# A change to a kernel

A Trainium2 kernel in raw Bass. Each change is traced through the code before it is run; then its result is given, and at the end why.

## The inputs

From the reference program:

~~~python
kernel_name = 'mk_cond_seq_d2_seqx_r4_d7c5d6'
~~~

The reference program's inputs, by name, type and shape:

~~~text
x: float32 [64, 64, 512]
itok_B_17_1546: int32 [64]
itok_B_1_2: int32 [64]
_lenS: int32 [64]
L0_cond_Wq: float32 [512, 512]
L0_cond_Wk: float32 [512, 512]
L0_cond_Wv: float32 [512, 512]
L0_cond_Wp: float32 [512, 512]
L0_cond_bp: float32 [512]
L0_cond_cW1: float32 [512, 2048]
L0_cond_cb1: float32 [2048]
L0_cond_cW2: float32 [2048, 512]
L0_cond_cb2: float32 [512]
L0_cond_mW1: float32 [1024, 2048]
L0_cond_mb1: float32 [2048]
L0_cond_mW2: float32 [2048, 512]
L0_cond_mb2: float32 [512]
L1_cond_W_down: float32 [3, 512, 256]
L1_cond_b_down: float32 [3, 256]
L1_cond_W_up: float32 [3, 256, 512]
L1_cond_b_up: float32 [3, 512]
L1_cond_gamma: float32 [3, 512]
L1_cond_beta: float32 [3, 512]
~~~

## The kernel

This version passes the check below. Parts that the changes do not touch are left out, as marked.

~~~python
from contextlib import ExitStack
import concourse.bass as bass
from concourse import mybir
P = 128
F32 = mybir.dt.float32
F32R = mybir.dt.float32r
I32 = mybir.dt.int32
ALU = mybir.AluOpType
ACT = mybir.ActivationFunctionType
AX_X = mybir.AxisListType.X
B, S, D = 64, 64, 512
H = 4 * D
# ... lines 13 to 16 left out
DC = D // P
JH = H // P
NP = TOK // P
# ... lines 20 to 45 left out
def program(nc, xT, xk, w1c, w1m, w2c, w2m, wqT, wkT, wvT, wp, bias, target, role,
# ... lines 47 to 51 left out
    with ctx:
# ... lines 53 to 77 left out
        pe_ = sb("p_exp", [P, P])
# ... lines 79 to 96 left out
            before = sb("before", [B, B], on=sorting)
# ... lines 98 to 200 left out
        s_mm, s_sum, mx_s, nmx_s, exp_s = sem("scores_mm"), sem("scores_summed"), sem("row_max"), sem("neg_max"), sem("exp_done")
        rinv_s, pn_s = sem("row_inverse"), sem("p_normalised")
# ... lines 203 to 473 left out
        def _(act):
# ... lines 475 to 494 left out
                    act.wait_ge(wa_out, DC if i < DC else 2 * DC)
                    src = wr[:, i, :] if i < DC else h1_tile[:, OB[i - DC], :]
                else:
                    k = i % 6
                    act.wait_ge(wa_in[k], 16 * (2 * s - 1 + i // 6 if k < 2 else s))
                    src = wr[:, k, :]
                ring_hi(ring_a(s, i), src, slice(0, D))
            def split_q(Q, k):
                cols = width(Q // NQ)
                if k in (0, 4, 5):
                    act.wait_ge(raw_in, raw_done(Q))
                else:
                    act.wait_ge(sums_s, 4 * Q + {1: 2, 2: 1, 3: 3, 6: 4}[k])
                ring_hi(ring_q(Q, k), wr[:, FORM[k], cols], cols)
            def split_next(Q, k):
                s, r = divmod(Q, 2 * NQ)
                if r < 2 * NQ - 1:
                    split_q(Q + 1, k)
                elif s + 1 < NS:
                    split_a(s + 1, k)
            def split_w2(Q, j):
                act.wait_ge(w2_loaded[j], 16 * (Q + 1))
                if Q and j == 0:
                    act.wait_ge(t2_half, Q)
                elif Q:
                    act.wait_ge(t2_mm, 4 * Q)
                nc.scalar.copy(w2_hi[:, j, :], w2_st[:, j, :]).then_inc(w2_hi_s, 1)
            def copy_p1(Q):
                act.wait_ge(prod[P1], Q + 1)
                nc.scalar.copy(pc[:, Q % 2, :], GB[Q // NQ % 2][0][:]).then_inc(p1_s, 1)
            def gelu(Q, which):
                gi = 4 * Q + which
                g, q = divmod(Q, NQ)
                if q == 0 and which in (C11, C21):
                    act.wait_ge(form_lo, NF * (g + 1))
                if q == 0 and g % 2 == 0 and g:
                    act.wait_ge(*((z2_stored, 8 * g) if which in (C11, C21) else (z1_stored, 8 * g)))
                if gi >= 2:
                    act.wait_ge(hlo_s, gi - 1)
                if which == C11:
                    act.wait_ge(prod[P2], Q + 1)
                else:
                    act.wait_ge(sum_s, 5 * Q + {C22: 3, C21: 4, C12: 5}[which])
                if Q:
                    act.wait_ge(*((t1_mm, Q) if which in (C11, C21) else (t2_mm, 4 * Q)))
                bias = bcol((MB1 if g % 2 else CB1) + q + (NQ if which in (C21, C22) else 0))
                src = hidden_src(Q, which)
                nc.scalar.activation(hidden_dst(which)[0], src, ACT.Gelu, bias=bias)
                nc.scalar.activation(half_f32(gi), src, ACT.Gelu, bias=bias).then_inc(gelu_s, 1)
            def form(g, i):
                s = g // 2
                if i in DIFF:
                    act.wait_ge(diff_s, 8 * g + DIFF[i] + 1)
                elif i in (4, 8):
                    n = 2 if i == 4 else 4
                    act.wait_ge(*((part_s, 4 * (2 * NQ * s + NQ - 1) + n) if g % 2 else (f2_s, DC * s + n)))
                else:
                    act.wait_ge(c1_s, DC * s + i + 1)
                nc.scalar.copy(forms[g % 2][:, i, 0, :], place(i)).then_inc(form_hi, 1)
            def quad(Q):
                q = Q % NQ
                if q:
                    for j in range(2):
                        split_w2(Q - 1, j)
                    copy_p1(Q)
                split_q(Q, P3)
                if q:
                    gelu(Q - 1, C22)
                    gelu(Q - 1, C12)
                for k in range(3):
                    split_next(Q, k)
                gelu(Q, C11)
                split_next(Q, 3)
                gelu(Q, C21)
                split_next(Q, 4)
                split_next(Q, 5)
            def tail(Q):
                for j in range(2):
                    split_w2(Q, j)
                gelu(Q, C22)
                gelu(Q, C12)
            def softmax(m):
                act.wait_ge(nmx_s, m + 1)
                for k in range(2):
                    r = slice(k * S, (k + 1) * S)
                    ins = nc.scalar.activation(pe_[r, r], s_sb[r, :], ACT.Exp, bias=nmx[r, :], scale=SCALE,
                                               accum_out=rs[r, :])
                ins.then_inc(exp_s, 1)
            def normalise_p(m):
                act.wait_ge(rinv_s, m + 1)
                nc.scalar.activation(pn[:], pe_[:], ACT.Copy, scale=rinv[:, 0:1]).then_inc(pn_s, 1)
            def split_xk(m):
                act.wait_ge(xk_loaded[m % 2], 16 * (m // 2 + 1))
                if m:
                    act.wait_ge(y_mm, 2 * m)
                nc.scalar.copy(xk_hi[:], xk_st[:, m % 2, :]).then_inc(xk_hi_s, 1)
            def split_pt(m):
                act.wait_ge(pt_mm, m + 1)
                nc.scalar.copy(pt_hl[:, 0], pt_part(s_bank(m))).then_inc(pt_hi_s, 1)
            def split_y(m, h):
                p = m % NP
                act.wait_ge(y_mm, m * 2 + h + 1)
                nc.scalar.copy(ys[m // NP % 2][:, 0, 2 * h:2 * h + 2, p * P:(p + 1) * P],
                               y_parts(v_bank(m, h))[:, :, 0]).then_inc(y_hi_s, 1)
            def query(s, i):
                act.wait_ge(proj_mm, 4 * DC * s + i + 1)
                nc.scalar.copy(ts[i // DC][:, 0, i % DC, :], Y[i % 2][:]).then_inc(t_hi_s, 1)
            def attended1(s, j):
                act.wait_ge(proj_mm, 4 * DC * s + 2 * DC + j + 1)
                if s and j == 0:
                    act.wait_ge(z1_ready, DC * s)
                    act.wait_ge(hlo_s, 8 * NQ * s)
                if s and j == 2:
                    act.wait_ge(z2_s, DC * s)
                bias = bcol(BP + OB[j])
                nc.scalar.activation(a_form[:, j, 0, :], Y[j % 2][:], ACT.Identity, bias=bias).then_inc(form_hi, 1)
                nc.scalar.activation(f1[:, OB[j], :], Y[j % 2][:], ACT.Identity, bias=bias).then_inc(f1_s, 1)
            def attended2(s, j):
                act.wait_ge(proj_mm, 4 * DC * s + 3 * DC + j + 1)
                if s and j == 0:
                    act.wait_ge(z2_ready, DC * s)
                nc.scalar.activation(f2[:, OB[j], :], Y[j][:], ACT.Identity, bias=bcol(BP + OB[j])).then_inc(f2_s, 1)
            def attention(s):
                m0, Q = 2 * NP * s, 2 * NQ * s
                for c in range(DC):
                    query(s, c)
                    if c == 1:
                        split_x(2 * s + 1)
                softmax(m0)
                normalise_p(m0)
# ... lines 625 to 650 stand in the diff
                    if p in (4, 5):
                        split_q(Q, p - 4)
                attended2(s, 0)
                split_q(Q, 2)
                attended2(s, 1)
                for i in (4, 5, 6):
                    form(2 * s, i)
                attended2(s, 2)
                split_q(Q, 3)
                split_q(Q, 4)
                form(2 * s, 7)
                attended2(s, 3)
                for i in range(8, 11):
                    form(2 * s, i)
                split_q(Q, 5)
                copy_p1(Q)
                for i in range(11, NF):
                    form(2 * s, i)
            def stage_c(s):
                for q in range(NQ):
                    quad(2 * NQ * s + q)
                Q = 2 * NQ * s + NQ
                tail(Q - 1)
                for i in range(9):
                    form(2 * s + 1, i)
                copy_p1(Q)
                for i in range(9, NF):
                    form(2 * s + 1, i)
            def stage_m(s):
                for q in range(NQ, 2 * NQ):
                    quad(2 * NQ * s + q)
                tail(2 * NQ * s + 2 * NQ - 1)
            def split_l1():
                act.wait_ge(prod[P3], 2 * NQ * NS)
                for load, w in ((0, wd_hi), (1, wu_hi)):
                    act.wait_ge(l1_loaded[load], 16)
                    for j in range(R):
                        nc.scalar.copy(w[:, j].rearrange("p k n -> p (k n)"), l1_st[:, j, :]).then_inc(l1_hi, 1)
            def split_z(n, u):
                if isinstance(n, int) and n < 2:
                    act.wait_ge(l1_lo, 2 * R)
                    act.wait_ge(bu_loaded, 16 * R)
                    act.wait_ge(sorted_s, 3)
                slot = u % 4
                act.wait_ge(zl[slot], (n - slot) * 8 + 32)
                src = zs[:, slot].rearrange("p k c s -> p c k s")
                nc.scalar.copy(z_hi[:, u % 2].rearrange("p c (k s) -> p c k s", k=2), src).then_inc(zh_s, 1)
                r = act.value_load(role_t[0:1, bass.ds(n, 1)], min_val=0, max_val=R - 1)
                for c in range(DC):
                    ins = nc.scalar.activation(zf[:, slot, c, :].rearrange("p (k s) -> p k s", k=2), src[:, c],
                                               ACT.Identity, bias=bucol[:, bass.ds(r, 1), c])
                ins.then_inc(zf_s, 1)
            split_x(0)
            for j in (1, 3):
                act.wait_ge(wa_mm, j + 1)
                nc.scalar.copy(wr[:, 0:DC, j * P:(j + 1) * P],
                               X[j][:].rearrange("p (j n) -> p j n", j=DC)).then_inc(wa_out, 1)
            for i in range(DC):
                split_a(0, i)
            for j in (1, 3):
                act.wait_ge(wa_mm, DC + j + 1)
                nc.scalar.copy(h1_tile[:, :, j * P:(j + 1) * P],
                               Y[j][:].rearrange("p (j n) -> p j n", j=DC)).then_inc(wa_out, 1)
            for i in (4, 5):
                split_a(0, i)
            act.wait_ge(zero_p, 1)
            act.wait_ge(const_in, 32)
            for s in range(NS):
                attention(s)
                if s == 0:
                    act.wait_ge(row_in, 2 * R * 16)
                    act.wait_ge(sorted_s, 3)
                    act.wait_ge(wa_stored[1], 16)
                stage_c(s)
                stage_m(s)
                if s + 1 < NS:
                    split_x(2 * s + 2)
            split_l1()
            for n in range(2):
                split_z(n, n)
# ... lines 731 to 749 left out
        def _(dve):
# ... lines 751 to 980 left out
                for j in range(2):
                    split_w2(Q, j)
                hidden_lo(Q, C22)
                hidden_lo(Q, C12)
            def row_max(m):
                dve.wait_ge(s_mm, m + 1)
                parts = s_parts(s_bank(m)).rearrange("p h n -> p n h")
                for k in range(2):
                    r = slice(k * S, (k + 1) * S)
                    ins = nc.vector.reduce_sum(s_sb[r, :], parts[r, r, :], AX_X)
                ins.then_inc(s_sum, 1)
                dve.wait_ge(s_sum, m + 1)
                nc.vector.reduce_max(mx[:], s_sb[:], AX_X).then_inc(mx_s, 1)
                dve.wait_ge(mx_s, m + 1)
                nc.vector.tensor_scalar(nmx[:], mx[:], -SCALE, None, ALU.mult).then_inc(nmx_s, 1)
            def inverse(m):
                dve.wait_ge(exp_s, m + 1)
                nc.vector.reciprocal(rinv[:], rs[:]).then_inc(rinv_s, 1)
            def split_xk(m):
                dve.wait_ge(xk_hi_s, m + 1)
                nc.vector.tensor_tensor(xk_lo[:], xk_st[:, m % 2, :], f32(xk_hi[:]),
                                        ALU.subtract).then_inc(xk_lo_s, 1)
            def split_pt(m):
                dve.wait_ge(pt_hi_s, m + 1)
                nc.vector.tensor_tensor(pt_hl[:, 1], pt_part(s_bank(m)), f32(pt_hl[:, 0]),
                                        ALU.subtract).then_inc(pt_lo_s, 1)
            def split_y(m):
                p = m % NP
                y = ys[m // NP % 2]
                for h in range(2):
                    part_ = (slice(None), slice(2 * h, 2 * h + 2), slice(p * P, (p + 1) * P))
                    dve.wait_ge(y_hi_s, m * 2 + h + 1)
                    nc.vector.tensor_tensor(y[:, 1][part_], y_parts(v_bank(m, h))[:, :, 0], f32(y[:, 0][part_]),
                                            ALU.subtract).then_inc(y_rest, 1)
                for h in range(2):
                    part_ = (slice(None), slice(2 * h, 2 * h + 2), slice(p * P, (p + 1) * P))
                    dve.wait_ge(y_rest, m * 2 + h + 1)
                    nc.vector.tensor_tensor(y[:, 1][part_], y_parts(v_bank(m, h))[:, :, 1], f32(y[:, 1][part_]),
                                            ALU.add).then_inc(y_lo_s, 1)
            def query(s, i):
                dve.wait_ge(t_hi_s, 2 * DC * s + i + 1)
                t = ts[i // DC]
                nc.vector.tensor_tensor(t[:, 1, i % DC, :], Y[i % 2][:], f32(t[:, 0, i % DC, :]),
                                        ALU.subtract).then_inc(t_lo_s, 1)
            def attended1(s, j):
                dve.wait_ge(form_hi, 2 * NF * s + j + 1)
                dve.wait_ge(f1_s, DC * s + j + 1)
                nc.vector.scalar_tensor_tensor(out=a_form[:, j, 1, :], in0=Y[j % 2][:], scalar=bcol(BP + OB[j]),
                                               in1=f32(a_form[:, j, 0, :]), op0=ALU.add,
                                               op1=ALU.subtract).then_inc(form_lo, 1)
            def rest(s, c):
                if c == 0:
                    dve.wait_ge(zr_in, 16 * (s + 1))
                    dve.wait_ge(zc_in, 16 * (s + 1))
                nc.vector.tensor_tensor(zr[:, c, :], zr[:, c, :], zc[:, c, :], ALU.add).then_inc(rest_s, 1)
            def z1_sum(s, c):
                dve.wait_ge(t1_mm, 2 * NQ * (s + 1))
                dve.wait_ge(rest_s, DC * s + c + 1)
                nc.vector.scalar_tensor_tensor(out=zr[:, c, :], in0=TB[1][c][:], scalar=bcol(MB2 + c),
                                               in1=zr[:, c, :], op0=ALU.add, op1=ALU.add).then_inc(z1_s, 1)
            def z1_clip(s, c):
                if c == 0:
                    dve.wait_ge(t2_mm, 8 * NQ * (s + 1))
                dve.wait_ge(z1_s, DC * s + c + 1)
                nc.vector.tensor_scalar(zb1[:, :, c, :], batches(zr[:, c, :]), 0.0, 1.0,
                                        ALU.max, ALU.min).then_inc(z1_ready, 1)
            def z2_sum(s, c):
                if c == 0:
                    dve.wait_ge(zc2_in, 16 * (s + 1))
                dve.wait_ge(part_s, 8 * NQ * (s + 1))
                nc.vector.tensor_tensor(f2[:, c, :], f2[:, c, :], zc[:, c, :], ALU.add).then_inc(z2_s, 1)
            def z2_clip(s, c):
                dve.wait_ge(z2_s, DC * s + c + 1)
                nc.vector.tensor_scalar(zb2[:, :, c, :], batches(f2[:, c, :]), 0.0, 1.0,
                                        ALU.max, ALU.min).then_inc(z2_ready, 1)
            def attention(s):
                m0, Q, g = 2 * NP * s, 2 * NQ * s, 2 * s
                for c in range(DC):
                    query(s, c)
                    if c:
# ... lines 1061 to 1089 stand in the diff
                    if p == 3:
# ... lines 1091 to 1101 stand in the diff
                difference(g, 6)
                form(g, 5)
                difference(g, 7)
                form(g, 6)
                split_q(Q, 3)
                split_q(Q, 4)
                form(g, 7)
                difference(g, 9)
                form(g, 8)
                difference(g, 10)
                form(g, 9)
                difference(g, 11)
                form(g, 10)
                split_q(Q, 5)
                difference(g, 12)
                form(g, 11)
                difference(g, 13)
                form(g, 12)
                form(g, 13)
            def stage_c(s):
                for q in range(NQ):
                    quad(2 * NQ * s + q)
                Q, g = 2 * NQ * s + NQ - 1, 2 * s + 1
                tail(Q)
                for i in range(DC):
                    cms1(s, i)
                for i in range(DC):
                    form(g, i)
                for i in range(DC):
                    part(Q, i)
                difference(g, 5)
                form(g, 4)
                difference(g, 6)
                form(g, 5)
                difference(g, 7)
                form(g, 6)
                difference(g, 9)
                form(g, 7)
                form(g, 8)
                difference(g, 10)
                form(g, 9)
                difference(g, 11)
                form(g, 10)
                difference(g, 12)
                form(g, 11)
                difference(g, 13)
                form(g, 12)
                form(g, 13)
            def stage_m(s):
                for q in range(NQ, 2 * NQ):
                    quad(2 * NQ * s + q)
                tail(2 * NQ * s + 2 * NQ - 1)
            def split_l1(load):
                w_hi, w_lo = ((wd_hi, wd_lo), (wu_hi, wu_lo))[load]
                for r in range(R):
                    dve.wait_ge(l1_hi, R * load + r + 1)
                    nc.vector.tensor_tensor(w_lo[:, r].rearrange("p k n -> p (k n)"), l1_st[:, r, :],
                                            f32(w_hi[:, r]).rearrange("p k n -> p (k n)"),
                                            ALU.subtract).then_inc(l1_lo, 1)
            def split_z(n, u):
                dve.wait_ge(zh_s, n + 1)
                pair = (slice(None), u % 2)
                nc.vector.tensor_tensor(z_lo[pair].rearrange("p c (k s) -> p c k s", k=2),
                                        zs[:, u % 4].rearrange("p k c s -> p c k s"),
                                        f32(z_hi[pair]).rearrange("p c (k s) -> p c k s", k=2),
                                        ALU.subtract).then_inc(zl_s, 1)
            sort_groups()
            for j in (0, 2):
                dve.wait_ge(wa_mm, j + 1)
                nc.vector.tensor_copy(wr[:, 0:DC, j * P:(j + 1) * P],
                                      X[j][:].rearrange("p (j n) -> p j n", j=DC)).then_inc(wa_out, 1)
            for c in range(DC):
                split_x(0, c)
            for i in range(DC):
                split_a(0, i)
            sort_halves()
            sort_slots()
            for j in (0, 2):
                dve.wait_ge(wa_mm, DC + j + 1)
                nc.vector.tensor_copy(h1_tile[:, :, j * P:(j + 1) * P],
# ... lines 1182 to 1252 left out
            for c in range(DC):
                z2_sum(s, c)
            unit(2, 2, True, True, False)
            for c in range(DC):
                z2_clip(s, c)
# ... lines 1258 to 1273 left out
        def _(pe):
# ... lines 1275 to 1312 left out
            def query(s, i, ks=range(DC)):
                if ks[0] == 0:
                    if s == 0 and i < 2:
                        pe.wait_ge(wa_out, 2 * DC)
                    elif i < 2:
                        pe.wait_ge(part_s, 8 * NQ * s - 3 + i)
                    else:
                        pe.wait_ge(t_lo_s, 2 * DC * s + i - 1)
                    pe.wait_ge(x_lo_s, 2 * DC * s + DC * (i // DC + 1))
                project(Y[i % 2], ring_a(s, i % DC), xs[i // DC], ks)
            def attended1(s, j, ks=range(DC)):
                if ks[0] == 0:
                    if j < 2:
                        pe.wait_ge(t_lo_s, 2 * DC * s + 2 * DC - 1 + j)
                    else:
                        pe.wait_ge(form_lo, 2 * NF * s + j - 1)
                        pe.wait_ge(f1_s, DC * s + j - 1)
                m = 2 * NP * s + NP
                project(Y[j % 2], ring_a(s, DC + j), y1, ks, lambda k: pe.wait_ge(y_lo_s, 2 * m - (k < 2)))
# ... lines 1332 to 1355 left out
            def turn_p(m):
                pe.wait_ge(pn_s, m + 1)
# ... lines 1358 to 1370 left out
            def attention(s):
                m0 = 2 * NP * s
                for c in range(DC):
                    query(s, c)
                scores(m0)
                query(s, DC)
                scores(m0 + 1)
                for p in range(NP):
                    m = m0 + p
                    turn_p(m)
                    for c, k in query2_step(p):
                        query(s, DC + c, (k,))
# ... lines 1383 to 1387 left out
                for p in range(NP, 2 * NP):
                    m, j = m0 + p, p - NP
                    if p == NP:
                        attended1(s, j)
                    turn_p(m)
                    if NP < p < 2 * NP - 1:
                        attended1(s, j)
                    if p + 2 < 2 * NP:
                        scores(m + 2)
                    if p == 2 * NP - 1:
                        attended1(s, j, (0, 1))
                    values(m)
                attended1(s, DC - 1, (2, 3))
# ... lines 1401 to 1621 left out
~~~

## The check

Each version is built for the chip and then run in the instruction-level simulator with its race detector on. The run must end, and the outputs must be finite and agree with the reference within bounds. A version can fail by a data race, a semaphore race, a deadlock, NaN or inf, wrong values, a read of memory that it has not written, or a refusal by the build. The simulator fills memory that was never written with NaN and refuses most reads of bytes that still belong to an earlier tile.

## Change 1, to the kernel above

~~~diff
--- before.py
+++ after.py
@@ -625,26 +625,26 @@
                 query(s, DC)
                 for p in range(2 * NP):
                     m = m0 + p
+                    split_xk(m)
                     if p == NP:
-                        attended1(s, 0)
-                    split_xk(m)
+                        softmax(m + 1)
                     split_pt(m)
+                    if p + 1 < 2 * NP and p not in (NP - 1, NP):
+                        softmax(m + 1)
                     if p and p != NP:
                         for h in range(2):
                             split_y(m - 1, h)
-                    if p == NP - 1:
+                    if p + 1 < 2 * NP and p != NP - 1:
+                        normalise_p(m + 1)
+                    if 0 < p < NP:
                         query(s, DC + p)
+                    if p in (NP - 1, 2 * NP - 1):
                         for h in range(2):
                             split_y(m, h)
-                    if p + 1 < 2 * NP:
+                    if p == NP - 1:
                         softmax(m + 1)
                         normalise_p(m + 1)
-                    if 0 < p < NP - 1:
-                        query(s, DC + p)
-                    if p > NP:
-                        if p == 2 * NP - 1:
-                            for h in range(2):
-                                split_y(m, h)
+                    if p >= NP:
                         attended1(s, p - NP)
                     if p in (0, 2):
                         split_a(s, 6 + p // 2)
@@ -1061,29 +1061,31 @@
                         split_x(2 * s + 1, c - 1)
                     if s:
                         z1_clip(s - 1, c)
+                        z2_sum(s - 1, c)
                 split_x(2 * s + 1, DC - 1)
                 row_max(m0)
                 inverse(m0)
                 query(s, DC)
                 for p in range(2 * NP):
                     m = m0 + p
+                    if p + 1 < 2 * NP and p != NP - 1:
+                        row_max(m + 1)
+                    split_xk(m)
                     if p == NP:
-                        attended1(s, 0)
-                    split_xk(m)
+                        inverse(m + 1)
                     split_pt(m)
+                    if p + 1 < 2 * NP and p not in (NP - 1, NP):
+                        inverse(m + 1)
                     if p and p != NP:
                         split_y(m - 1)
+                    if 0 < p < NP:
+                        query(s, DC + p)
+                    if p in (NP - 1, 2 * NP - 1):
+                        split_y(m)
                     if p == NP - 1:
-                        query(s, DC + p)
-                        split_y(m)
-                    if p + 1 < 2 * NP:
                         row_max(m + 1)
                         inverse(m + 1)
-                    if 0 < p < NP - 1:
-                        query(s, DC + p)
-                    if p > NP:
-                        if p == 2 * NP - 1:
-                            split_y(m)
+                    if p >= NP:
                         attended1(s, p - NP)
                     if p in (0, 2):
                         split_a(s, 6 + p // 2)
@@ -1091,11 +1093,8 @@
                         weight_sums(Q)
                     if p in (4, 5):
                         split_q(Q, p - 4)
-                    if s and p in (1, 2):
-                        z2_sum(s - 1, 2 * p - 2)
-                        z2_sum(s - 1, 2 * p - 1)
-                    if s and p in (3, 4, 5, 6):
-                        z2_clip(s - 1, p - 3)
+                    if s and p in (1, 2, 4, 5):
+                        z2_clip(s - 1, (1, 2, 4, 5).index(p))
                 split_q(Q, 2)
                 difference(g, 5)
                 form(g, 4)
~~~

### Trace

**Step 1. The hunks, in order.**
- ACT `attention`, loop over p: `attended1(s, 0)` moves from the head of trip NP to its tail. `softmax(m + 1)` moves up, before `split_y`, except in trip NP-1, and in trip NP before `split_pt`. `normalise_p(m + 1)` follows `split_y(m - 1)`, except in trip NP-1. Touches `pe_`, `s_sb`, `nmx`, `rs`, `rinv`, `pn`, `pt_hl`; `exp_s`, `pn_s`, `form_hi`, `f1_s`.
- DVE `attention`, head: `z2_sum(s - 1, c)` joins `z1_clip` in the c loop. Touches `f2`, `zc`, `z2_s`, `zc2_in`, `part_s`.
- DVE loop: `row_max(m + 1)` moves to the head of a trip, `inverse(m + 1)` goes around `split_pt(m)`, `attended1(s, 0)` moves late. Touches the score banks, `s_sb`, `mx`, `nmx`, `rinv`.
- DVE tail: the old `z2_sum` calls go; `z2_clip` runs at p = 1, 2, 4, 5 instead of 3 to 6.

**Step 2. The new orders by hand.** `NP` and `TOK` are partly out of sight, but DC = 512/128 = 4, and `query(s, DC + p)` with `attended1(s, p - NP)` fits NP = 4. With m0 = 0:
- ACT: softmax0, norm0, query4. p0: xk0, pt0, softmax1, norm1. p1: xk1, pt1, softmax2, y0, norm2, query5. p2: xk2, pt2, softmax3, y1, norm3, query6. p3: xk3, pt3, y2, query7, y3, softmax4, norm4. p4: xk4, softmax5, pt4, norm5, att0. p5: xk5, pt5, softmax6, y4, norm6, att1. p6: the same with softmax7, y5, norm7, att2. p7: xk7, pt7, y6, y7, att3.
- DVE: rowmax0, inv0, query4. p0: rowmax1, xk0, pt0, inv1. p1: rowmax2, xk1, pt1, inv2, y0, query5. p3: xk3, pt3, y2, query7, y3, rowmax4, inv4. p4: rowmax5, xk4, inv5, pt4, att0. p7: xk7, pt7, y6, y7, att3.

Each of softmax, normalise, row_max, inverse, split_y and query appears once per index, in ascending order on both engines.

**Step 3. Can `row_max(m + 1)` overwrite `s_sb` or `nmx` while `softmax(m)` reads them?** On DVE, `inverse(m)` always stands earlier, with `dve.wait_ge(exp_s, m + 1)`. At p = 4, rowmax5 follows inv4, which waited for `exp_s` 5. Closed by that wait.

**Step 4. Can `softmax(m + 1)` spoil `rs` under `inverse(m)`, or `pe_` under `normalise_p(m)`?** On ACT, `normalise_p(m)` precedes `softmax(m + 1)` in every trip, and its `act.wait_ge(rinv_s, m + 1)` means that the reciprocal has read `rs`. The `pe_` read and the next write are on ACT, which the Trainium skill's TensorE page calls strict FIFO. In addition, softmax(m+1) waits for `nmx_s`.

**Step 5. Can `inverse(m + 1)` overwrite `rinv` under `normalise_p(m)`?** It waits `exp_s` m+2. That increment comes from softmax(m+1), which is queued behind normalise(m) on ACT. The relation is present in every trip, p = 4 included: inv5 waits for softmax5, behind norm4.

**Step 6. `pn` has one copy.** `normalise_p(m + 1)` must follow PE's transpose of P(m). The trip that looks dangerous is p = 4, where softmax5 passes pt4. However, norm5 still stands after pt4, whose `act.wait_ge(pt_mm, m + 1)` shows that the transpose is done. softmax5 writes only `pe_` and `rs`; `turn_p` begins with `pe.wait_ge(pn_s, m + 1)`, which is a wait on `pn`'s writer. Its operand line is left out.

**Step 7. `pt_hl` and `xk_hi` against `values(m - 1)`.** `split_xk(m)` still precedes `split_pt(m)` and waits `y_mm` 2m. Thus pt4 is behind `y_mm` 8. Unchanged.

**Step 8. PSUM: does DVE's `row_max(m + 1)` now meet PE or ACT in one bank?** It may run beside `turn_p(m)` and ACT's `split_pt(m)`, which use `s_bank(m)`. The Trainium skill's PSUM page makes any two engines in one bank and quadrant a collision, so s_bank(m+1) must be a different bank. The body of `s_bank` is left out. The printed PE order issues `scores(m0)`, `query(s, DC)`, `scores(m0 + 1)`, then `turn_p(m0)`, and in the second half `scores(m + 2)` before the next `turn_p`, so two score results are live at once; this fits alternate banks, which cannot be confirmed from printed lines.

**Step 9. Does moving softmax5 ahead of pt4 close a cycle?** softmax5 needs rowmax5, which needs `s_mm` 6, that is scores(5). The printed second half issues only scores(6) and scores(7), so scores(5) stands in lines 1383 to 1387 at the latest, ahead of attended1(0) and turn_p(4) on PE. Whatever it waits for there cannot be pt4, since turn_p(4) comes later on the same queue. DVE reaches rowmax5 after inv4, without needing pt4 or att0. Then pt4 runs and values(4) follows. No cycle.

For the other trips, rowmax(m+1) at the head needs scores(m+1). For m = 0 it is issued before turn_p(0); for m = 5, scores(6) is in PE's trip 4, after turn_p(4) and before values(4). It may need pt(4), which both engines finish in trip 4. This closes.

**Step 10. Late `attended1(s, 0)`.** PE's attended1(0) writes `Y[0]` after `t_lo_s` 7, and attended1(1) writes `Y[1]` after 8. attended1(2), in PE's trip 6, is the first to reuse `Y[0]`, waiting `form_lo` 1 and `f1_s` 1. Those come from ACT and DVE at the end of trip 4. What precedes them there is xk4, softmax5, pt4, norm5, none of which waits for PE's trip 6. PE's trip 7 needs att1 from trip 5. `form_hi` still counts attended1 0 to 3 before `form` 4.

**Step 11. Queries.** query5 at p1, query6 at p2 and query7 at p3 are in the same trips as before. query7 still precedes y3 and rowmax4, so scores(4), which needs the second query block, is not starved.

**Step 12. `z2_sum` in the head loop.** It writes `f2[:, c, :]` after `dve.wait_ge(part_s, 8 * NQ * (s + 1))`, called with s-1. PE's query(s, 0) and query(s, 1) already wait `part_s` 8·NQ·s - 3 and - 2. No printed DVE line of `attention` calls `part`, so the parts precede the head. The other wait is `zc2_in` 16·s, for c = 0. Could that load stand behind a store which needs all four `z1_ready`? Then z2_sum 0 would block z1_clip 1. The DMA queue is left out; no printed line makes that dependence. This is the open risk.

**Step 13. Consumers of `z2_sum` and `z2_clip`.** `z2_clip` indices 0 to 3 run at p = 1, 2, 4, 5, each behind `z2_s`. ACT's attended1 for j = 2 waits `z2_s` DC·s, now met earlier. attended2 waits `z2_ready` DC·s after the p loop, and DVE reaches all four by p = 5. `zb2`'s earlier store is covered by the gelu wait on `z2_stored` in the preceding stage.

**Step 14. Weighing.** Operands, shapes and engines are unchanged, and all single-copy buffers keep a closing wait. The riskiest new access is softmax5 writing `pe_` and `rs` before pt4, closed by norm4's `rinv_s` wait. The remaining doubts are the unseen `zc2` load order and `s_bank`. The forecast is a pass.

Verdict before the run: it passes the check (chance of passing: 79 in 100).

### Result

The version failed with a data race.

~~~text
RaceCondition: Single-core race (core 0)
WRITE(p_exp) without proper synchronization with prior op READ(p_exp) which is Activation instruction #75, but this WRITE is only synchronized with Activation instructions through #74.
Prior Instruction I-2100 : ACT Activation wait:S[row_inverse]>=5 out=[dt.float32@p_norm_set:[[128, 128], [1, 128]]] in=[dt.float32@p_exp_set:[[128, 128], [1, 128]], 0, dt.float32@rinv_set:[[1, 128], [1, 1]], 0] func=ActivationFunctionType.Copy  update:S[p_normalised]++1
Current Instruction I-2105 : ACT Activation wait:S[neg_max]>=6 out=[dt.float32@p_exp_set:[[128, 64], [1, 64]], dt.float32@rs_set:[[1, 64], [1, 1]]] in=[dt.float32@s_sb_set:[[64, 64], [1, 64]], dt.float32@nmx_set:[[1, 64], [1, 1]], 0.04419417382415922, 0] func=ActivationFunctionType.Exp 
~~~

## Trying a fix

The message names a read of `p_exp` by the Copy that waits `row_inverse` >= 5, which is `normalise_p(4)`, and a write by the Exp that waits `neg_max` >= 6, which is `softmax(5)`. ACT is known to be done only through #74, while the read is #75. Step 4 met this pair but took ACT's queue order for completion. Elsewhere `split_pt(m)` stands between them, and its `pt_mm` wait follows `turn_p(m)` and thus `pn_s` m + 1. The line `softmax(m + 1)` under `if p == NP:` passes `split_pt(4)`; `split_xk(4)` waits only for older work, and `neg_max` 6 needs `exp_s` 5, not `normalise_p(4)`. A repair must supply completion of `normalise_p(m - 1)`. A `pn_s` wait inside `softmax` keeps the early place.

~~~diff
--- before.py
+++ after.py
@@ -575,4 +575,6 @@
                 gelu(Q, C12)
             def softmax(m):
+                if m:
+                    act.wait_ge(pn_s, m)
                 act.wait_ge(nmx_s, m + 1)
                 for k in range(2):
~~~

`pn_s` reaches m exactly when `normalise_p(m - 1)` has completed, and that call always stands earlier on ACT, so the wait closes the `pe_` race without a cycle. In the other trips it is already met through `pt_mm`. No count changes. The remaining risk is a second fault hidden by the first: the order of the `zc` load behind the earlier `z2_sum`, or a score bank in the lines left out. A pass is likely. Chance of passing: 85 in 100.

The patched version passed the check.

The run confirms that the `p_exp` race is gone and that the rest of the change passes with it; the version was not run on a chip. The wait cures the fault. It gives up only the queueing of `softmax(5)` before `normalise_p(4)` completes, and likewise in later stages; its place ahead of `split_pt(4)` stays. That `pt_mm` follows `pn_s` rests on left-out lines of `turn_p`.

## Why change 1 failed

The rule comes from the message: queue order on ACT does not count here, and ACT must be known complete through the instruction that last read the buffer, by a semaphore chain to it or to a later ACT compute instruction, or by an explicit drain. Before the change, `act.wait_ge(pt_mm, m + 1)` in `split_pt(m)` stood ahead of every `softmax(m + 1)` and supplied that chain. Harm on a chip is unclear: the Trainium skill calls ScalarE strict FIFO, but also says that back-to-back ACTIVATEs overlap.

The trace in hindsight. Step 4 took ACT's queue order for completion of the `pe_` read, and added that "softmax(m+1) waits for `nmx_s`", without following that count back. Step 14 named the right access, softmax5 writing `pe_` before pt4, but closed it by "norm4's `rinv_s` wait". That wait orders norm4 after inverse4; it does not make softmax5 wait until norm4 has completed. So the claim of step 14 that all single-copy buffers keep a closing wait is false for `pe_`. Step 6 saw that softmax5 passes pt4, yet asked only about `pn`.

The printed code gives a hint: DVE waits on its own results, as in `dve.wait_ge(s_sum, m + 1)` and `dve.wait_ge(mx_s, m + 1)`, so program order alone is not relied on there for a read after a write. Listing what `act.wait_ge(pt_mm, m + 1)` had ordered before the move would have exposed p == NP.

Step 5 also uses queue order, for `rinv` at p = 4, but there `inverse(5)` waits for `exp_s` 6, which a later ACT compute instruction raises; the message names no such pair. The doubts of steps 8 and 12 did not come true: the patched version passed with the early `z2_sum` calls and the early `row_max` in place.

To carry over. When a change moves a compute write to a single-copy buffer ahead of a wait on the same engine, trace the remaining semaphore chain, or an explicit drain, to the completion of the compute instruction that last read the buffer, or of a later compute instruction on the reader's engine; under this checker queue order, as on ACT here, does not close it.
